# A change to a kernel

A Trainium2 kernel in raw Bass. Each change is traced through the code before it is run; then its result is given, and at the end why.

## The inputs

From the reference program:

~~~python
kernel_name = 'mk_vit_tower_d2_tok_img256_r4_a0c09e'
~~~

The reference program's inputs, by name, type and shape:

~~~text
x: float32 [8, 3, 128, 128]
L0_tok_Wp: float32 [768, 64]
L0_tok_bp: float32 [64]
L0_tok_W1: float32 [2, 64]
L0_tok_b1: float32 [64]
L0_tok_W2: float32 [64, 64]
L0_tok_b2: float32 [64]
L0_attn_Wq: float32 [512, 64]
L0_attn_Wk: float32 [64, 64]
L0_attn_Wv: float32 [64, 64]
L0_attn_Wo: float32 [64, 512]
L0_ffn_attention_mask: float32 [8, 1, 1, 1024]
L0_ffn_wr: float32 [64, 1]
L0_ffn_br: float32 [1]
L0_ffn_w1: float32 [64, 256]
L0_ffn_b1: float32 [256]
L0_ffn_w2: float32 [256, 64]
L0_ffn_b2: float32 [64]
L1_attn_edge_index: int32 [2, 16384]
L1_attn_edge_attr: float32 [16384, 3]
L1_attn_Wq: float32 [64, 64]
L1_attn_bq: float32 [64]
L1_attn_Wk: float32 [64, 64]
L1_attn_bk: float32 [64]
L1_attn_Wv: float32 [64, 64]
L1_attn_bv: float32 [64]
L1_attn_Wo: float32 [64, 64]
L1_attn_bo: float32 [64]
L1_attn_We: float32 [3, 8]
L1_attn_be: float32 [8]
L1_ffn_router_w: float32 [8, 64]
L1_ffn_w1: float32 [8, 64, 64]
L1_ffn_b1: float32 [8, 64]
L1_ffn_w2: float32 [8, 64, 64]
L1_ffn_b2: float32 [8, 64]
~~~

## The kernel

This version passes the check below. Parts that the changes do not touch are left out, as marked.

~~~python
import numpy as np
import concourse.bass as bass
from concourse import mybir
from contextlib import ExitStack
P = 128
BATCH, CH, SIDE, PATCH = 8, 3, 128, 16
NP = SIDE // PATCH
TOK = NP * NP
D = 64
HEADS = 8
HD = D // HEADS
EXPERTS = 8
HID = 4 * D
KX = CH * PATCH * PATCH // P
SC0 = 1.0 / float(np.sqrt(np.float32(8)))
SC0_INV = float(np.nextafter(np.float32(1) / np.float32(SC0), np.float32(4)))
FIELDS = {
    "wp": [("Wp", P, KX * D)],
    "pos": [("posW2", D + 2, D), ("posW1", 3, D), ("grid", 3, P)],
    "ident": [("ident", P, P), ("col_idx", P, 1), ("row_pow", P, 2)],
    "attn0": [("Wq0", P, 4 * D), ("Wk0", P, D), ("WoT", P, 4 * D)],
    "both": [("WvT", D, 2 * D), ("w1f", D, HID), ("wr", D, 1), ("Wq1", D, 2 * P), ("Wk1", D, 2 * P), ("Wv1", D, D)],
# ... lines 23 to 30 left out
TWICE = ("both", "expert")
def width(group):
    return sum(n for _, _, n in FIELDS[group])
def vit_tower(nc, I, packs, out):
    fp32 = mybir.dt.float32
# ... lines 36 to 38 left out
    ALU = mybir.AluOpType
    ACT = mybir.ActivationFunctionType
    X = mybir.AxisListType.X
    NT = BATCH * TOK
    SLOTS = NT // P
    HALF = NT // 2
    EDGES = I["L1_attn_edge_index"].shape[1]
    ROWE = EDGES // P
    KSEL = max(1, TOK // 2) - 1
    EPS = 1e-5
    WARM = 12
    EXPO = 127
    ABSENT = D * EXPO
    ctx = ExitStack()
    with ctx:
        def sb(name, shape, dt=fp32):
            return ctx.enter_context(nc.sbuf_tensor(name, shape, dt))
        def sem(name):
            return ctx.enter_context(nc.semaphore(name))
        pack = {g: sb(f"pack_{g}", [P, width(g)]) for g in FIELDS}
        at = {}
        for g, fields in FIELDS.items():
            o = 0
            for name, parts, n in fields:
                at[name] = pack[g][0:P if g in TWICE else parts, o:o + n]
                o += n
        Wp = at["Wp"].rearrange("k (q d) -> k q d", d=D)
        posW2, posW1, grid = at["posW2"], at["posW1"], at["grid"]
        ident = at["ident"]
        Wq0 = at["Wq0"].rearrange("p (k c) -> p k c", c=D)
        Wk0, WvT, col_idx, row_pow_f = at["Wk0"], at["WvT"], at["col_idx"], at["row_pow"]
        WoT = at["WoT"].rearrange("p (q d) -> p q d", d=D)
        w1f, b2f, ones_row, wr, br, b1f = at["w1f"], at["b2f"], at["ones_row"], at["wr"], at["br"], at["b1f"]
        w2f = at["w2f"].rearrange("p (k d) -> p k d", d=D)
        eye2, earlier = at["eye2"], at["earlier"]
        WqP = at["Wq1"].rearrange("d (g n) -> d g n", g=2)
        WkP = at["Wk1"].rearrange("d (g n) -> d g n", g=2)
        Wv1, Wo1, bv_rep, bo_rep, WeB, bq1, bk1 = (at[n] for n in ("Wv1", "Wo1", "bv_rep", "bo_rep", "We", "bq1", "bk1"))
        rwT, b2e, b1e = at["rwT"], at["b2e"], at["b1e"]
        w1e = at["w1e"].rearrange("d (e f) -> d e f", f=D)
        w2e = at["w2e"].rearrange("p (q d) -> p q d", d=D)
        earlier8 = at["earlier8"].rearrange("p (e f) -> p e f", e=EXPERTS)
        Xt = sb("Xt", [P, 2, KX, HALF])
        warm = sb("warm", [P, 512], bf16)
        iota16 = sb("iota16", [P, 16, P], bf16)
# ... lines 84 to 91 left out
        G = sb("G", [P, HEADS, D])
# ... lines 93 to 103 left out
        kbias = sb("kbias", [P, 2, TOK])
        wsum = sb("wsum", [P, KX + 1])
        wmean = sb("wmean", [P, KX + 1])
        Wpc = sb("Wpc", [P, KX, D])
        posc = sb("posc", [D + 2, D])
        meanT = sb("meanT", [P, HALF])
        hM = sb("hM", [P, HALF])
# ... lines 111 to 145 left out
        ET = sb("ET", [P, SLOTS, 4, P])
# ... lines 147 to 167 left out
        psum = ctx.enter_context(nc.psum_tensor("psum", [P, 8, 512], fp32))
        B = [psum[:, i, :] for i in range(8)]
        in_ids, in_wp, in_pos, in_ident, in_attn0, in_both, in_mid, in_expert, in_moe = (
            sem(f"in_{n}") for n in ("ids", "wp", "pos", "ident", "attn0", "both", "mid", "expert", "moe"))
        in_x = [sem(f"in_x{i}") for i in range(2)]
        in_attr, out_done = sem("in_attr"), sem("out_done")
        s_warm, const_edge, const_l1, const_moe = (sem(n) for n in ("warm_ready", "const_edge", "const_l1", "const_moe"))
        s_blk, s_centre = sem("mean64_ready"), sem("centre_ready")
        s_posh, s_posh_ev, s_g, s_g_ev, s_bq = sem("posh_ps"), sem("posh_ready"), sem("g_ps"), sem("g_ready"), sem("bq_scaled")
        s_hot, s_expo, s_expo_ev = sem("onehot_ready"), sem("expo_ps"), sem("expo_read")
        s_key, s_keyT = sem("key_ready"), sem("keyT_ps")
        s_edge, s_attrT, s_attrT_ev = sem("edge_ready"), sem("attrT_ps"), sem("attrT_ready")
        s_eb, s_biasP, s_kb, s_kb_ev = sem("edgebias_ps"), sem("biasP_ready"), sem("kbias_ps"), sem("kbias_ready")
        s_wsum, s_wpc, s_wmean = sem("weight_sums"), sem("weights_centred"), sem("weight_means")
        s_hm, s_hm_ev = sem("token_mean_ps"), sem("token_mean_ready")
        s_h, s_hc, s_sq, s_var, s_lv, s_rs, s_x = (sem("h_ready"), sem("centred_ps"), sem("square_ready"), sem("variance_ps"),
# ... lines 184 to 191 left out
        s_m0, s_m0_ev, s_o0 = sem("mix0_ps"), sem("mix0_ready"), sem("attn0_ps")
        s_wr, s_hid, s_gelu, s_y = sem("weights_ps"), sem("hid_ps"), sem("gelu_ready"), sem("ffn_ps")
        s_cmp, s_rank, s_gate, s_yg, s_res = (sem("ahead_ready"), sem("rank_ps"), sem("gate_ready"), sem("gated_ready"),
                                              sem("residual_ready"))
        s_h2, s_woc, s_boc, s_boc_ev = sem("h2_ready"), sem("wo1_centred"), sem("bias_col_ps"), sem("bias_col_ready")
        s_vec = sem("vector_step")
        s_q1, s_q1_ev, s_k1, s_k1_ev = sem("q1_ps"), sem("q1_ready"), sem("k1_ps"), sem("k1_ready")
        s_v1, s_v1_ev = sem("v1_ps"), sem("v1_ready")
        s_sc1, s_mx1, s_sub1, s_exp1 = sem("scores1_ps"), sem("max1_done"), sem("shifted1"), sem("exp1_done")
# ... lines 201 to 212 left out
        def bc(ap, axis, n):
            u = ap.unsqueeze(axis)
            shape = list(u.shape)
            shape[axis] = n
            return u.broadcast_to(shape)
        @block.sync
        def _(sp):
            def load(dst, src, s):
                sp.dma_start(dst, src).then_inc(s, 16)
# ... lines 222 to 235 left out
        def _(pool):
            gp = nc.gpsimd
            gp.iota(iota16[:, :, :], [[1, 16], [0, P]], base=0, channel_multiplier=0,
                    allow_small_or_imprecise_dtypes=True).then_inc(const_edge, 1)
            gp.memset(mean64[:, :], 0.0).then_inc(s_blk, 1)
            pool.wait_ge(s_blk, 1)
            for c in range(2):
                half = slice(c * D, (c + 1) * D)
                gp.memset(mean64[half, half], 1.0 / D).then_inc(s_blk, 1)
                pool.wait_ge(s_blk, c + 2)
            gp.memset(eps[:, :], EPS).then_inc(s_blk, 1)
            pool.wait_ge(in_ident, 16)
            gp.tensor_copy(row_pow[:, :], row_pow_f).then_inc(const_edge, 1)
# ... lines 249 to 257 left out
            pool.wait_ge(s_wsum, 3)
            gp.tensor_scalar(wmean[:, 0:KX], wsum[:, 0:KX], 1.0 / D, None, ALU.mult).then_inc(s_wmean, 1)
            gp.tensor_scalar(wmean[0:D + 2, KX:KX + 1], wsum[0:D + 2, KX:KX + 1], 1.0 / D, None, ALU.mult).then_inc(s_wmean, 1)
            def scaled_Wo(s, u, ready):
                pool.wait_ge(s_rinv, ready)
                gp.tensor_tensor(WoS[:, s, 4 * u:4 * u + 4, :].rearrange("p (b n) d -> p b n d", b=2),
                                 bc(WoT[:, 2 * u:2 * u + 2, :], 1, 2),
                                 bc(top0[:, 2, s, 4 * u:4 * u + 4].rearrange("p (b n) -> p b n", b=2), 3, D),
                                 ALU.mult).then_inc(s_wos, 1)
# ... lines 267 to 287 left out
            pool.wait_ge(in_moe, 16)
            gp.tensor_copy(sel3[:, :, :].rearrange("k q m -> k (q m)"), at["sel3"]).then_inc(const_moe, 1)
            gp.tensor_scalar(bar[:, :, :], earlier8, -2e-38, None, ALU.mult).then_inc(s_bar, 1)
            pool.wait_ge(s_yg, 1)
# ... lines 292 to 300 left out
        def _(act):
            sc = nc.scalar
            act.dma_start(ids[:, :], I["L1_attn_edge_index"][1, :].rearrange("(p e) -> p e", p=P)).then_inc(in_ids, 16)
            act.dma_start(pack["pos"][0:D + 2, :], packs["pos"][0:D + 2, :]).then_inc(in_pos, 16)
            act.dma_start(pack["ident"][:, :], packs["ident"]).then_inc(in_ident, 16)
            sc.preload_act_table_set("natural_log_exp_and_others")
            def deviation(k):
                HC, V = ((B[1], B[2]), (B[7], B[0]), (B[0], B[1]), (B[6], B[1]))[k]
                act.wait_ge(s_hc, k + 1)
                if k == 3:
                    act.wait_ge(s_boc_ev, 1)
                    sc.activation(sq[k][:, :], HC[:, 0:HALF], ACT.Square, bias=bo_col[:, 1:2]).then_inc(s_sq, 1)
                else:
                    sc.activation(sq[k][:, :], HC[:, 0:HALF], ACT.Square).then_inc(s_sq, 1)
                if k == 0:
                    sc.activation(hT[0][:, :], HC[:, 0:HALF], ACT.Copy).then_inc(s_h, 1)
                act.wait_ge(s_blk, 4)
                act.wait_ge(s_var, k + 1)
                sc.activation(lv[k][:, :], V[:, 0:HALF], ACT.Ln, bias=eps[:, 0:1]).then_inc(s_lv, 1)
# ... lines 320 to 330 left out
            def mixed(s):
                act.wait_ge(s_m0, s + 1)
                sc.activation(M0[:, s, :], B[2 * s][:, 0:D], ACT.Copy).then_inc(s_m0_ev, 1)
# ... lines 334 to 355 left out
            for k in range(2):
                act.wait_ge(s_hid, k + 1)
                sc.activation(hid[:, k, :].rearrange("p (c t) -> p c t", c=2), psum[:, 4 * k:4 * k + 2, 0:HALF],
                              ACT.Gelu_apprx_tanh, bias=b1f[:, k:k + 1]).then_inc(s_gelu, 1)
            sc.preload_act_table_set("natural_log_exp_and_others")
            deviation(2)
# ... lines 362 to 368 left out
            def exp1(s):
                act.wait_ge(s_sub1, s + 1)
                sc.activation(E1[:, s, :, :], E1[:, s, :, :], ACT.Exp).then_inc(s_exp1, 1)
            def et_copy(s):
                act.wait_ge(s_et, s + 1)
                bank = B[2 + s % 2]
                sc.activation(ET[:, s, :, :].rearrange("p q n -> p (q n)"), bank[:, :], ACT.Copy).then_inc(s_et_ev_a, 1)
            exp1(0)
            exp1(1)
# ... lines 378 to 382 left out
            for c in range(2):
                act.wait_ge(s_ctxT, c + 1)
                bank = (B[7], B[0])[c]
                sc.activation(ctxT[:, c * HALF:(c + 1) * HALF], bank[0:D, 0:HALF], ACT.Copy).then_inc(s_ctxT_ev, 1)
            deviation(3)
            sc.preload_act_table(ACT.Gelu)
            act.wait_ge(in_moe, 16)
            for q in range(4):
                if q == 2:
                    act.wait_ge(s_lgd, 1)
                    sc.activation(lgt[:, :, :], lgd[:, :, :], ACT.Tanh, scale=0.5).then_inc(s_lgt, 1)
                act.wait_ge(s_eh, q // 2 + 1)
                first, at_ = 4 + q // 2 * 2, q % 2 * HALF
                sc.activation(ge[:, q, :].rearrange("p (c t) -> p c t", c=2), psum[:, first:first + 2, at_:at_ + HALF],
                              ACT.Gelu, bias=b1e[:, q:q + 1]).then_inc(s_eg, 1)
            act.wait_ge(s_ct, 1)
            sc.activation(combT[:, :], B[2][0:EXPERTS, :], ACT.Copy).then_inc(s_ct_ev, 1)
            act.wait_ge(s_fin, 1)
            sc.activation(yT[:, 0, :], B[0][:, 0:P], ACT.Identity, bias=bo_col[:, 0:1]).then_inc(s_yT_a, 1)
            act.wait_ge(s_yR, 1)
            sc.activation(h4_v[:, 0, :, :], B[2][:, 0:P].rearrange("p (c d) -> p c d", c=2), ACT.Copy).then_inc(s_out_a, 1)
            act.wait_ge(s_out_v, 1)
            act.dma_start(out_v[1], h4_v[:, 1, :, :]).then_inc(out_done, 16)
        @block.vector
        def _(dve):
            ve = nc.vector
            step = [0]
            def link(ins):
                step[0] += 1
                ins.then_inc(s_vec, 1)
                dve.wait_ge(s_vec, step[0])
            ve.memset(warm[:, :], 0.0).then_inc(s_warm, 1)
            ve.memset(posh[D:D + 2, :], 1.0).then_inc(s_warm, 1)
            dve.wait_ge(in_ids, 16)
            link(ve.tensor_scalar(idf[:, 0, :], ids[:, :], 0.0, float(TOK), ALU.is_lt, ALU.mult))
            link(ve.tensor_tensor(idf[:, 1, :], ids[:, :], idf[:, 0, :], ALU.add))
            link(ve.tensor_scalar(idf[:, 2, :], idf[:, 1, :], float(TOK), -1.0, ALU.min, ALU.max))
            for k in range(4):
                ins = ve.tensor_scalar(idb[:, k, :], idf[:, 2, :], float(-16 * k), None, ALU.add)
            link(ins)
            dve.wait_ge(const_edge, 1)
            def hot(k):
                ve.tensor_tensor(onehot[:, 16 * k:16 * k + 16, :], bc(idb[:, k, :], 1, 16), iota16[:, :, :],
                                 ALU.is_equal).then_inc(s_hot, 1)
            def centred(dst, src, sums, n):
                ve.tensor_reduce(sums, src, X, ALU.add).then_inc(s_wsum, 1)
                dve.wait_ge(s_wsum, n)
                ve.scalar_tensor_tensor(dst, bc(sums, len(src.shape) - 1, D), -1.0 / D, src, ALU.mult, ALU.add).then_inc(s_wpc, 1)
            dve.wait_ge(in_wp, 16)
            centred(Wpc[:, 0:2, :], Wp[:, 0:2, :], wsum[:, 0:2], 1)
            centred(Wpc[:, 2:KX, :], Wp[:, 2:KX, :], wsum[:, 2:KX], 2)
            dve.wait_ge(in_pos, 16)
            centred(posc[:, :].unsqueeze(1), posW2.unsqueeze(1), wsum[0:D + 2, KX:KX + 1], 3)
            hot(0)
            hot(1)
            hot(2)
            hot(3)
            dve.wait_ge(in_ident, 16)
            dve.wait_ge(s_blk, 3)
            ve.tensor_tensor(centre[:, :], ident, mean64[:, :], ALU.subtract).then_inc(s_centre, 1)
            def normal(k):
                HC = (B[1], B[7], B[0])[k]
                dve.wait_ge(s_hc, k + 1)
                dve.wait_ge(s_rs, k + 1)
                ve.tensor_tensor(xC[k][:, :], HC[:, 0:HALF], rs[k][:, :], ALU.mult).then_inc(s_x, 1)
            dve.wait_ge(s_g, 1)
            ve.tensor_copy(G[:, 0:HEADS:2, :], B[6][:, 0:256].rearrange("p (q c) -> p q c", c=D)).then_inc(s_g_ev, 1)
            ve.tensor_copy(G[:, 1:HEADS:2, :], B[5][:, 0:256].rearrange("p (q c) -> p q c", c=D)).then_inc(s_g_ev, 1)
            normal(0)
            for c in range(2):
                there, here = slice(c * D, (c + 1) * D), slice((1 - c) * D, (2 - c) * D)
                ve.tensor_tensor(xS[there, :], B[1][here, 0:HALF], rs[0][here, :], ALU.mult).then_inc(s_xs, 1)
            for u in range(2):
                dve.wait_ge(s_q0, 2 * u + 2)
                ve.tensor_copy(q0[:, 1, :, 2 * u:2 * u + 2, :].rearrange("p b q t -> p q b t"),
                               B[6 + u][:, :].rearrange("p (q b t) -> p q b t", q=2, b=4)).then_inc(s_q0_v, 1)
                if u == 0:
                    dve.wait_ge(s_expo, 4)
                    ve.tensor_scalar(expo[:, :, :], B[0][:, 0:2 * TOK].bitcast(i32).rearrange("p (j u) -> p j u", u=2),
                                     23, None, ALU.logical_shift_right).then_inc(s_expo_ev, 1)
            def softmax0_max(s):
                S = psum[:, 2 * s:2 * s + 2, 0:HALF].rearrange("p m (q t) -> p m q t", t=TOK)
                dve.wait_ge(s_sc0, s + 1)
                ve.tensor_reduce(top0[:, 0, s, :].rearrange("p (m q) -> p m q", m=2), S, X, ALU.max,
                                 negate=True).then_inc(s_mx0, 1)
            def softmax0_sum(s, heads, done):
                ve.tensor_reduce(top0[:, 1, s, heads], E0[:, s, heads, :], X, ALU.add).then_inc(s_sum0, 1)
                dve.wait_ge(s_sum0, done)
                ve.reciprocal(top0[:, 2, s, heads], top0[:, 1, s, heads]).then_inc(s_rinv, 1)
            softmax0_max(0)
            dve.wait_ge(s_mx0, 1)
            ve.tensor_scalar(shift[:, :], top0[:, 0, 0, :], SC0, None, ALU.mult).then_inc(s_shift, 1)
            softmax0_max(1)
            softmax0_max(2)
            for u in range(2):
# ... lines 478 to 502 left out
            link(ve.tensor_scalar(edge[:, 1:2], edge[:, 0:1], float(ABSENT), None, ALU.is_ge))
            link(ve.tensor_scalar(edge_u[:, 0:1], edge[:, 0:1], float(-ABSENT), 0.0, ALU.add, ALU.max))
            dve.sem_inc(s_edge, 1)
            dve.wait_ge(in_mid, 16)
            ve.tensor_reduce(row_sum[:, 0:1], Wo1, X, ALU.add).then_inc(s_woc, 1)
            ve.tensor_reduce(row_sum[0:1, 1:2], bo_rep[0:1, :], X, ALU.add).then_inc(s_woc, 1)
            dve.wait_ge(s_woc, 2)
            ve.scalar_tensor_tensor(Wo1c[:, :], row_sum[:, 0:1].broadcast_to([D, D]), -1.0 / D, Wo1, ALU.mult, ALU.add).then_inc(s_woc, 1)
            ve.scalar_tensor_tensor(bo1c[:, :], row_sum[0:1, 1:2].broadcast_to([1, D]), -1.0 / D, bo_rep[0:1, :], ALU.mult,
                                    ALU.add).then_inc(s_woc, 1)
            dve.wait_ge(s_boc, 1)
            ve.tensor_copy(bo_col[:, :], B[2][:, HALF:HALF + 2]).then_inc(s_boc_ev, 1)
            normal(1)
            dve.wait_ge(s_wr, 1)
            dve.wait_ge(in_mid, 16)
            W = B[2][:, 0:HALF].rearrange("p (b n) -> p b n", n=TOK)
            link(ve.scalar_tensor_tensor(wdiag[:, :, :], W, br, bc(eye2, 1, 4), ALU.add, ALU.mult))
            link(ve.tensor_reduce(wcol[:, :], wdiag[:, :, :], X, ALU.add))
            link(ve.scalar_tensor_tensor(gap[:, :, :], W, br, bc(wcol[:, :], 2, TOK), ALU.add, ALU.subtract))
            dve.wait_ge(s_gbar, 1)
            ve.tensor_tensor(ahead_h[:, :, :], gap[:, :, :], bc(gate_bar[:, :], 1, 4), ALU.is_gt).then_inc(s_cmp, 1)
            link(ve.tensor_scalar(wB[:, :, :].rearrange("p b n -> p (b n)"), B[2][:, 0:HALF], br, None, ALU.add))
            dve.wait_ge(s_rank, 1)
            ve.scalar_tensor_tensor(gateB[:, :], B[5][:, 0:HALF], float(TOK - 1 - KSEL), wB[:, :, :].rearrange("p b n -> p (b n)"),
                                    ALU.is_gt, ALU.mult).then_inc(s_gate, 1)
            dve.wait_ge(s_gate, 1)
            dve.wait_ge(s_y, 1)
            ve.tensor_tensor(yG[:, :], B[6][:, 0:HALF], gateB[:, :], ALU.mult).then_inc(s_yg, 1)
            dve.wait_ge(s_attrT, 1)
            ve.tensor_copy(attrT[:, :], B[7][0:4, 0:TOK]).then_inc(s_attrT_ev, 1)
            dve.wait_ge(s_eb, 1)
            dve.wait_ge(const_l1, 2)
            ve.tensor_scalar(biasP[:, :, :].rearrange("j g (h k) -> j g h k", h=4)[:, :, :, HD:HD + 1].rearrange("j g h k -> j g (h k)"),
                             B[7][0:TOK, D:D + HEADS].rearrange("j (g h) -> j g h", g=2), edge[:, 1:2], None, ALU.mult).then_inc(s_biasP, 1)
            dve.wait_ge(s_kb, 1)
            for g in range(2):
                ins = ve.tensor_scalar(kbias[:, g, :], B[7][:, g * TOK:(g + 1) * TOK], bk1[:, g:g + 1],
                                       None, ALU.add)
            ins.then_inc(s_kb_ev, 1)
            normal(2)
            dve.wait_ge(s_kb_ev, 1)
            for c in range(2):
                dve.wait_ge(s_k1, c + 3)
                if c == 1:
                    dve.wait_ge(s_q1, 3)
                    dve.wait_ge(s_bq, 1)
                    ve.tensor_scalar(qT1[:, 1, 0:HALF], B[3][:, 0:HALF], SC0, bq_scaled[:, 1:2], ALU.mult,
                                     ALU.add).then_inc(s_q1_v, 1)
                for g in range(2):
                    ve.tensor_tensor(kT1[:, g, c * HALF:(c + 1) * HALF].rearrange("p (b n) -> p b n", n=TOK),
                                     B[5 + 2 * c][:, g * HALF:(g + 1) * HALF].rearrange("p (b n) -> p b n", n=TOK),
                                     bc(kbias[:, g, :], 1, 4), ALU.add).then_inc(s_k1_ev, 1)
            dve.wait_ge(const_l1, 6)
            def softmax1_shift(s):
                c, j = s // 2, s % 2
                S = psum[:, 4 * c:4 * c + 4, j * P:(j + 1) * P].rearrange("p q (g t) -> p q g t", t=TOK)
                top = top1[:, s, :].rearrange("p (q g) -> p q g", g=2)
                dve.wait_ge(s_sc1, c + 1)
                ve.tensor_reduce(top, S, X, ALU.max).then_inc(s_mx1, 1)
                dve.wait_ge(s_mx1, s + 1)
                ve.tensor_tensor(E1[:, s, :, :].rearrange("p (q g) t -> p q g t", g=2), S, bc(top, 3, TOK),
                                 ALU.subtract).then_inc(s_sub1, 1)
            for s in range(SLOTS):
                softmax1_shift(s)
            dve.wait_ge(s_v1, 2)
            for u in range(2):
                half = slice(u * TOK, (u + 1) * TOK)
                ins = ve.tensor_tensor(vB[half, :, :, u * (HD + 1):u * (HD + 1) + HD].rearrange("p (c b) q k -> p c b q k", c=2),
                                       psum[half, 0:2, 0:HALF].rearrange("p c (b q k) -> p c b q k", b=4, k=HD)[:, :, :, 4 * u:4 * u + 4, :],
                                       bc(bc(bv_rep[half, :].rearrange("p (q k) -> p q k", k=HD)[:, 4 * u:4 * u + 4, :], 1, 4), 1, 2),
                                       ALU.add)
            ins.then_inc(s_v1_ev, 1)
            dve.wait_ge(s_et, 4)
            ve.tensor_copy(ET[:, 3, :, :].rearrange("p q n -> p (q n)"), B[3][:, :]).then_inc(s_et_ev_v, 1)
            for c in range(2):
                sl = slice(2 * c, 2 * c + 2)
                C = (B[4], B[5])[c][:, 0:2 * HEADS * (HD + 1)].rearrange("p (s q k) -> p s q k", s=2, k=HD + 1)
                dve.wait_ge(s_av, c + 1)
                link(ve.reciprocal(rden[:, sl, :], C[:, :, :, HD]))
                for g in range(2):
                    ins = ve.tensor_tensor(ctxn[:, sl, 32 * g:32 * g + 32].rearrange("p s (q k) -> p s q k", k=HD),
                                           C[:, :, g:HEADS:2, 0:HD], bc(rden[:, sl, g:HEADS:2], 3, HD), ALU.mult)
                ins.then_inc(s_ctx, 1)
            dve.wait_ge(s_hc, 4)
            dve.wait_ge(s_boc_ev, 1)
            dve.wait_ge(s_rs, 4)
            ve.scalar_tensor_tensor(xC[3][:, :], B[6][:, 0:HALF], bo_col[:, 1:2], rs[3][:, :], ALU.add, ALU.mult).then_inc(s_x, 1)
            dve.wait_ge(s_lg, 1)
            link(ve.tensor_copy(lg[:, :, :].rearrange("p s e -> p (s e)"), B[2][:, 0:SLOTS * EXPERTS]))
            dve.wait_ge(in_moe, 16)
            other = bc(lg[:, :, :], 2, EXPERTS)
            own = bc(lg[:, :, :], 3, EXPERTS)
            bt = [better[:, n, :, :].rearrange("p (s e) f -> p s e f", e=EXPERTS) for n in range(2)]
# ... lines 596 to 616 left out
            for q in range(4):
                dve.wait_ge(s_eg, q + 1)
                dve.wait_ge(s_cr, q + 1)
                parts = [tile.rearrange("p (c s t) -> p c s t", c=2, s=2)
                         for tile in (gs[:, q, :], ge[:, q, :], B[4 + q])]
                for js in (slice(0, 2),) if q < 3 else (slice(0, 1), slice(1, 2)):
                    o, i, w = (tile[:, :, js, :] for tile in parts)
                    ve.tensor_tensor(o, i, w, ALU.mult).then_inc(s_gs, 1)
            dve.wait_ge(s_fin, 2)
            ve.tensor_scalar(yT[:, 1, :], B[1][:, 0:P], bo_col[:, 0:1], None, ALU.add).then_inc(s_yT_v, 1)
            dve.wait_ge(s_yR, 2)
            ve.tensor_copy(h4_v[:, 1, :, :], B[3][:, 0:P].rearrange("p (c d) -> p c d", c=2)).then_inc(s_out_v, 1)
        @block.tensor
        def _(pe):
            mm = nc.tensor.matmul
            rows = [slice(c * D, (c + 1) * D) for c in range(2)]
            def tr(o, i, n):
                return nc.tensor.transpose(o, i, ident[0:n, 0:n])
            def keep_clock(bank, n):
                for _ in range(n):
                    mm(B[bank][:, :], lhsT=warm[:, 0:P], rhs=warm[:, :], start=True, stop=True)
            pe.wait_ge(s_warm, 1)
            keep_clock(1, WARM - 2)
            def embed(q):
                for c in range(2):
                    ins = mm(B[1][rows[c], 0:HALF], lhsT=Wpc[:, q, :], rhs=Xt[:, c, q, :], start=False, stop=(q == KX - 1))
                return ins
            def last_rows(k):
                pe.wait_ge(s_hot, k + 1)
                pe.wait_ge(const_edge, 2)
                for j in range(16 * k, 16 * k + 16):
                    ins = mm(B[0][:, 2 * j:2 * j + 2], lhsT=onehot[:, j, :], rhs=row_pow[:, :], start=True, stop=True)
                ins.then_inc(s_expo, 1)
            def head_products(k):
                for c in range(2):
                    mm(B[6][rows[c], k * D:(k + 1) * D], lhsT=Wq0[0:D, k, :], rhs=Wk0[0:D, :], start=True, stop=True)
                    ins = mm(B[5][rows[c], k * D:(k + 1) * D], lhsT=Wq0[D:P, k, :], rhs=Wk0[D:P, :], start=True, stop=True)
                return ins
            def token_mean(q):
                pe.wait_ge(s_wmean, 1)
                for c in range(2):
                    ins = mm(B[3][rows[c], 0:HALF], lhsT=wmean[:, q:q + 1].broadcast_to([P, D]), rhs=Xt[:, c, q, :],
                             start=False, stop=(q == KX - 1), skip_group_check=True)
                return ins
            pe.wait_ge(in_pos, 16)
            mm(B[4][0:D, 0:P], lhsT=posW1, rhs=grid, start=True, stop=True).then_inc(s_posh, 1)
            pe.wait_ge(s_wpc, 3)
            pe.wait_ge(s_posh_ev, 1)
            pe.wait_ge(s_warm, 2)
            for c in range(2):
                mm(B[1][rows[c], 0:HALF], lhsT=posc[:, :], rhs=bc(posh[:, :], 1, 2), start=True, stop=False)
            keep_clock(3, 1)
            pe.wait_ge(in_x[0], 16)
            for q in range(4):
                embed(q)
            last_rows(0)
            pe.wait_ge(in_x[1], 16)
            embed(4)
            embed(5).then_inc(s_hc, 1)
            pe.wait_ge(in_attn0, 16)
            head_products(0)
            head_products(1)
            pe.wait_ge(s_sq, 1)
            mm(B[2][:, 0:HALF], lhsT=mean64[:, :], rhs=sq[0][:, :], start=True, stop=True).then_inc(s_var, 1)
            head_products(2)
            head_products(3).then_inc(s_g, 1)
            last_rows(1)
            last_rows(2)
            pe.wait_ge(s_x, 1)
            pe.wait_ge(s_g_ev, 2)
            for u in range(2):
                for n in range(2):
                    hp = 2 * u + n
                    for c in range(2):
                        ins = mm(B[4 + 2 * c + u][:, n * HALF:(n + 1) * HALF], lhsT=G[rows[c], 2 * hp:2 * hp + 2, :],
                                 rhs=xC[0][rows[c], :], start=True, stop=True)
                        if n == 1:
                            ins.then_inc(s_q0, 1)
            pe.wait_ge(in_both, 32)
            pe.wait_ge(s_lv, 1)
            for c in range(2):
                ins = mm(B[2 + c][:, 0:HALF], lhsT=WvT[rows[c], :], rhs=xC[0][rows[c], :], start=True, stop=True)
            ins.then_inc(s_v0, 1)
            last_rows(3)
            def scores0(s):
                c, j = s // 2, s % 2
                for n in range(2):
                    if c == 0:
                        pe.wait_ge(s_q0_a, n + 1)
                    else:
                        pe.wait_ge(s_q0_v, n + 1)
                    for b in range(2):
                        tok = slice((2 * j + b) * TOK, (2 * j + b + 1) * TOK)
                        col = (2 * b + n) * TOK
                        for m in range(2):
                            ins = mm(B[2 * s + m][:, col:col + TOK], lhsT=q0[rows[m], c, 2 * j + b, 2 * n:2 * n + 2, :],
                                     rhs=(xC[0] if m == c else xS)[rows[m], tok], start=(n == 0 and b == 0),
                                     stop=(s == 0 and n == 1 and b == 1), skip_group_check=True)
                ins.then_inc(s_sc0, 1)
            def shift0(s):
                pe.wait_ge(s_mx0, s + 1)
                for m in range(2):
                    ins = mm(B[2 * s + m][:, 0:HALF], lhsT=ident, rhs=bc(top0[:, 0, s, 4 * m:4 * m + 4], 2, TOK),
                             start=False, stop=True, skip_group_check=True)
                ins.then_inc(s_sub0, 1)
            def mix0(s):
                c, j = s // 2, s % 2
                pe.wait_ge(s_wos, (2, 4, 5, 6)[s])
                if s == 2:
                    pe.wait_ge(s_wosa, 1)
# ... lines 727 to 734 left out
            def out0(s):
                c, j = s // 2, s % 2
                pe.wait_ge(s_m0_ev, s + 1)
                pe.wait_ge(s_v0_ev, 1)
                pe.wait_ge(s_exp0, 2)
                for b in range(2):
                    tok = slice((2 * j + b) * TOK, (2 * j + b + 1) * TOK)
                    ins = mm(B[1 + 4 * b][rows[c], j * TOK:(j + 1) * TOK], lhsT=M0[rows[b], s, :], rhs=v0[rows[b], c, tok],
                             start=True, stop=True)
                ins.then_inc(s_o0, 1)
# ... lines 745 to 754 left out
            pe.wait_ge(s_exp0h, 2)
            keep_clock(0, 1)
            mix0(0)
            pe.wait_ge(s_exp0, 1)
            pe.wait_ge(s_wmean, 2)
            for c in range(2):
                mm(B[3][rows[c], 0:HALF], lhsT=wmean[0:D + 2, KX:KX + 1].broadcast_to([D + 2, D]), rhs=bc(posh[:, :], 1, 2),
                   start=True, stop=False, skip_group_check=True)
            mix0(1)
            out0(0)
            mix0(2)
            out0(1)
            mix0(3)
            out0(2)
            out0(3)
            pe.wait_ge(s_key, 1)
            tr(B[2][0:TOK, 0:P], last[:, 0, :], P).then_inc(s_keyT, 1)
            token_mean(0)
            pe.wait_ge(s_centre, 1)
            pe.wait_ge(s_h, 2)
            mm(B[7][:, 0:HALF], lhsT=centre[:, :], rhs=hT[1][:, :], start=True, stop=True).then_inc(s_hc, 1)
            token_mean(1)
            pe.wait_ge(s_sq, 2)
            mm(B[0][:, 0:HALF], lhsT=mean64[:, :], rhs=sq[1][:, :], start=True, stop=True).then_inc(s_var, 1)
            pe.wait_ge(in_mid, 16)
            for c in range(2):
                mm(B[6][rows[c], 0:HALF], lhsT=b2f, rhs=bc(ones_row, 1, 2), start=True, stop=False)
            pe.wait_ge(s_woc, 4)
            for n, row in enumerate((bo_rep[0:1, :], bo1c[:, :])):
                for c in range(2):
                    ins = mm(B[2][rows[c], HALF + n:HALF + n + 1], lhsT=row, rhs=ones_row[:, 0:1], start=True, stop=True)
            ins.then_inc(s_boc, 1)
            token_mean(2)
            pe.wait_ge(s_edge, 1)
            pe.wait_ge(s_boc_ev, 1)
            pe.wait_ge(s_x, 2)
            for c in range(2):
                ins = mm(B[2][rows[c], 0:HALF], lhsT=wr[rows[c], :].broadcast_to([D, D]), rhs=xC[1][rows[c], :],
                         start=True, stop=True)
            ins.then_inc(s_wr, 1)
            for k in range(2):
                for c in range(2):
                    ins = mm(B[4 * k + c][:, 0:HALF], lhsT=w1f[rows[c], k * P:(k + 1) * P],
                             rhs=xC[1][rows[c], :], start=True, stop=True)
                ins.then_inc(s_hid, 1)
            pe.wait_ge(in_attr, 16)
            pe.wait_ge(const_l1, 3)
            tr(B[7][0:4, 0:TOK], attr[:, :], TOK).then_inc(s_attrT, 1)
            token_mean(3)
            for k in range(2):
                pe.wait_ge(s_gelu, k + 1)
                for c in range(2):
                    ins = mm(B[6][rows[c], 0:HALF], lhsT=w2f[:, k, :], rhs=hid[:, k, c * HALF:(c + 1) * HALF], start=False,
                             stop=(k == 1))
            ins.then_inc(s_y, 1)
            pe.wait_ge(const_l1, 1)
            pe.wait_ge(s_cmp, 1)
            for c in range(2):
                ins = mm(B[5][rows[c], 0:HALF], lhsT=ones_h[rows[c], :], rhs=ahead_h[rows[c], :, :].rearrange("p b n -> p (b n)"),
                         start=True, stop=True)
            ins.then_inc(s_rank, 1)
            pe.wait_ge(s_res, 1)
            mm(B[0][:, 0:HALF], lhsT=centre[:, :], rhs=resT[:, :], start=True, stop=False)
            pe.wait_ge(s_yg, 1)
            mm(B[0][:, 0:HALF], lhsT=centre[:, :], rhs=yG[:, :], start=False, stop=True).then_inc(s_hc, 1)
            pe.wait_ge(s_attrT_ev, 1)
            mm(B[7][0:TOK, D:D + HEADS], lhsT=attrT[:, :], rhs=WeB, start=True, stop=True).then_inc(s_eb, 1)
            keep_clock(2, 1)
            pe.wait_ge(s_sq, 3)
            mm(B[1][:, 0:HALF], lhsT=mean64[:, :], rhs=sq[2][:, :], start=True, stop=True).then_inc(s_var, 1)
            pe.wait_ge(s_biasP, 1)
            for g in range(2):
                ins = mm(B[7][:, g * TOK:(g + 1) * TOK], lhsT=biasP[:, g, :], rhs=ident[0:TOK, 0:TOK],
                         start=True, stop=True)
            ins.then_inc(s_kb, 1)
            token_mean(4)
            token_mean(5).then_inc(s_hm, 1)
            pe.wait_ge(s_x, 3)
            pe.wait_ge(s_kb_ev, 1)
            for W, first, done in ((WkP, 5, s_k1), (WqP, 4, s_q1)):
                for g in range(2):
                    for c in range(2):
                        if first == 4 and c == 0 and g == 1:
                            pe.wait_ge(s_hm_ev, 1)
                        bank, at = (3, 0) if first == 4 and c == 0 and g == 1 else (first + 2 * c, g * HALF)
                        mm(B[bank][:, at:at + HALF], lhsT=W[rows[c], g, :], rhs=xC[2][rows[c], :],
                           start=True, stop=True).then_inc(done, 1)
            def scores1(c):
                pe.wait_ge(s_q1_ev, 2 * c + 1)
                pe.wait_ge(s_q1_v, 1)
                pe.wait_ge(s_k1_ev, 2 * c + 2)
                for j in range(2):
                    for g in range(2):
                        col = (2 * j + g) * TOK
                        for hh in range(4):
                            rows_ = slice(32 * hh, 32 * hh + HD + 1)
                            for b in range(2):
                                tok = c * HALF + j * P + b * TOK
                                ins = mm(B[4 * c + hh][b * D:(b + 1) * D, col:col + TOK], lhsT=qT1[rows_, g, tok:tok + TOK],
                                         rhs=kT1[rows_, g, tok:tok + TOK], start=True, stop=True)
                ins.then_inc(s_sc1, 1)
            def values1(c):
                pe.wait_ge(s_sub1, 2)
                for b in range(4):
                    for u in range(2):
                        ins = mm(B[c][rows[u], b * D:(b + 1) * D], lhsT=xC[2][rows[c], b * TOK:(b + 1) * TOK],
                                 rhs=Wv1[rows[c], :], start=True, stop=True)
                ins.then_inc(s_v1, 1)
            def probsT(s):
                pe.wait_ge(s_exp1, s + 1)
                bank = B[2 + s % 2]
                for q in range(4):
                    ins = tr(bank[:, q * P:(q + 1) * P], E1[:, s, 2 * q:2 * q + 2, :], P)
                ins.then_inc(s_et, 1)
            def context(c):
                for j in range(2):
                    s = 2 * c + j
                    if s < 3:
                        pe.wait_ge(s_et_ev_a, s + 1)
                    else:
                        pe.wait_ge(s_et_ev_v, 1)
                    for q in range(4):
                        for b in range(2):
                            col = (j * 4 + q) * 2 * (HD + 1)
                            ins = mm((B[4], B[5])[c][b * D:(b + 1) * D, col:col + 2 * (HD + 1)],
                                     lhsT=ET[:, s, q, b * TOK:(b + 1) * TOK], rhs=vB[:, 2 * s + b, q, :], start=True, stop=True)
                ins.then_inc(s_av, 1)
            scores1(0)
            pe.wait_ge(s_k1_ev, 4)
            pe.wait_ge(s_q1_ev, 3)
            keep_clock(4, 6)
            scores1(1)
            pe.wait_ge(s_sub1, 2)
            probsT(0)
            keep_clock(3, 2)
            probsT(1)
            values1(0)
            values1(1)
            pe.wait_ge(s_et_ev_a, 1)
            keep_clock(2, 1)
            probsT(2)
            pe.wait_ge(s_sub1, 4)
# ... lines 897 to 903 left out
            for c in range(2):
# ... lines 905 to 908 left out
                if c == 0:
                    keep_clock(3, 2)
            keep_clock(3, 1)
            for c in range(2):
                pe.wait_ge(s_ctxT_ev, c + 1)
                ins = mm(B[6][rows[c], 0:HALF], lhsT=Wo1c[:, :], rhs=ctxT[:, c * HALF:(c + 1) * HALF], start=False, stop=True,
                         skip_group_check=True)
            ins.then_inc(s_hc, 1)
            keep_clock(3, 2)
            pe.wait_ge(s_sq, 4)
            mm(B[1][:, 0:HALF], lhsT=mean64[:, :], rhs=sq[3][:, :], start=True, stop=True).then_inc(s_var, 1)
            keep_clock(2, 5)
            pe.wait_ge(s_rwb, 3)
            pe.wait_ge(s_x, 4)
# ... lines 923 to 933 left out
            Y = (B[0], B[1])
            blocks = [slice(j * P, (j + 1) * P) for j in range(2)]
            pe.wait_ge(s_res3, 1)
            for j in range(2):
                mm(Y[j][:, 0:P], lhsT=ident, rhs=resT3[:, blocks[j]], start=True, stop=False, skip_group_check=True)
                for c in range(2):
                    mm(Y[j][rows[c], 0:P], lhsT=Wo1, rhs=ctxT[:, c * HALF + j * P:c * HALF + (j + 1) * P], start=False, stop=False,
                       skip_group_check=True)
            keep_clock(3, 1)
            pe.wait_ge(s_comb, 5)
            pe.wait_ge(const_moe, 2)
# ... lines 945 to 962 left out
            for q in range(4):
                for j in range(2):
                    pe.wait_ge(s_gs, q + 1 if q < 3 else 4 + j)
                    for c in range(2):
                        ins = mm(Y[j][rows[c], 0:P], lhsT=w2e[:, q, :], rhs=gs[:, q, c * HALF + j * P:c * HALF + (j + 1) * P],
# ... lines 968 to 974 left out
_OUTS = [((8, 64, 64), 'float32')]
def kernel(**inputs):
# ... lines 977 to 981 left out
    I = {name: _np.asarray(value) for name, value in inputs.items()}
    f4 = _np.float32
    def blocks(a, axis):
        a = _np.moveaxis(a, axis, -1)
        o = _np.zeros(a.shape[:-1] + (2, 4, 32), f4)
        o[..., :HD] = a.reshape(a.shape[:-1] + (2, 4, HD))
        return o.reshape(a.shape[:-1] + (2, P))
    n = _np.arange(NP, dtype=f4) / f4(NP - 1)
    t = _np.arange(P) % TOK
    grid = _np.stack([_np.tile(_np.repeat(n, NP), 2), _np.tile(_np.tile(n, NP), 2), _np.ones(P, f4)])
# ... lines 992 to 1001 left out
    sel3[_np.arange(3 * EXPERTS), _np.tile(e8, 3)] = 1
    wo = I["L0_attn_Wo"].reshape(D, TOK, 2, 2, 2)
    fields = {
        "Wp": I["L0_tok_Wp"].reshape(KX, P, D).transpose(1, 0, 2),
        "posW2": _np.concatenate([I["L0_tok_W2"], I["L0_tok_b2"][None], I["L0_tok_bp"][None]]),
        "posW1": _np.concatenate([I["L0_tok_W1"], I["L0_tok_b1"][None]]),
        "grid": grid,
# ... lines 1009 to 1049 left out
    x = I["x"].reshape(2, 4, CH, NP, PATCH, NP, PATCH)
    x = x.transpose(2, 4, 6, 0, 1, 3, 5).reshape(KX, P, 2, 4 * TOK)
    arrays["x"] = _np.ascontiguousarray(x.transpose(1, 2, 0, 3))
    packs = {}
    for name in list(arrays):
        a = arrays.pop(name)
        arrays[f"in_{name}_dram"] = a
        packs[name] = nc.dram_tensor(f"in_{name}_dram", a.shape, _mybir.dt.from_np(a.dtype), kind="ExternalInput").ap()
    args = {}
    for name in ("L1_attn_edge_index", "L1_attn_edge_attr"):
        a = _np.ascontiguousarray(I[name])
        arrays[f"in_{name}_dram"] = a
        args[name] = nc.dram_tensor(f"in_{name}_dram", a.shape, _mybir.dt.from_np(a.dtype), kind="ExternalInput").ap()
    outs = []
    for i, (shape, dtype) in enumerate(_OUTS):
        dt = _mybir.dt.from_np(_np.dtype(dtype))
        outs.append(nc.dram_tensor(f"out_{i}_dram", shape, dt, kind="ExternalOutput").ap())
    vit_tower(nc, args, packs, outs[0])
    r = _run(nc, [arrays], core_ids=[0])
    return r.results[0]["out_0_dram"]
~~~

## The check

Each version is built for the chip and then run in the instruction-level simulator with its race detector on. The run must end, and the outputs must be finite and agree with the reference within bounds. A version can fail by a data race, a semaphore race, a deadlock, NaN or inf, wrong values, a read of memory that it has not written, or a refusal by the build. The simulator fills memory that was never written with NaN and refuses most reads of bytes that still belong to an earlier tile. The race detector takes semaphore waits and drains, with what follows from them, as order. Queue order serves between TensorE's matmuls and transposes, except in the row-tile case below; on another engine it does not order a compute instruction's write after an earlier compute instruction's read, whatever the distance. It also counts as data races, when nothing orders them, two engines on one PSUM bank and 32-partition quadrant, reads included; two matmuls from different row tiles of one tiling mode into one bank and quadrant; and two Pool instructions in which different Q7 cores both read or both write the same 16 partitions, the cores being counted from each operand's start partition. A wait on an engine's compute instruction covers its earlier compute instructions. Most reads of SBUF or PSUM bytes last written under another tensor's name are refused, padding included.

## Change 1, to the kernel above

~~~diff
--- before.py
+++ after.py
@@ -428,11 +428,11 @@
                 ve.tensor_reduce(sums, src, X, ALU.add).then_inc(s_wsum, 1)
                 dve.wait_ge(s_wsum, n)
                 ve.scalar_tensor_tensor(dst, bc(sums, len(src.shape) - 1, D), -1.0 / D, src, ALU.mult, ALU.add).then_inc(s_wpc, 1)
+            dve.wait_ge(in_pos, 16)
+            centred(posc[:, :].unsqueeze(1), posW2.unsqueeze(1), wsum[0:D + 2, KX:KX + 1], 1)
             dve.wait_ge(in_wp, 16)
-            centred(Wpc[:, 0:2, :], Wp[:, 0:2, :], wsum[:, 0:2], 1)
-            centred(Wpc[:, 2:KX, :], Wp[:, 2:KX, :], wsum[:, 2:KX], 2)
-            dve.wait_ge(in_pos, 16)
-            centred(posc[:, :].unsqueeze(1), posW2.unsqueeze(1), wsum[0:D + 2, KX:KX + 1], 3)
+            centred(Wpc[:, 0:2, :], Wp[:, 0:2, :], wsum[:, 0:2], 2)
+            centred(Wpc[:, 2:KX, :], Wp[:, 2:KX, :], wsum[:, 2:KX], 3)
             hot(0)
             hot(1)
             hot(2)
@@ -542,13 +542,13 @@
             normal(2)
             dve.wait_ge(s_kb_ev, 1)
             for c in range(2):
-                dve.wait_ge(s_k1, c + 3)
                 if c == 1:
                     dve.wait_ge(s_q1, 3)
                     dve.wait_ge(s_bq, 1)
                     ve.tensor_scalar(qT1[:, 1, 0:HALF], B[3][:, 0:HALF], SC0, bq_scaled[:, 1:2], ALU.mult,
                                      ALU.add).then_inc(s_q1_v, 1)
                 for g in range(2):
+                    dve.wait_ge(s_k1, 2 * g + c + 1)
                     ve.tensor_tensor(kT1[:, g, c * HALF:(c + 1) * HALF].rearrange("p (b n) -> p b n", n=TOK),
                                      B[5 + 2 * c][:, g * HALF:(g + 1) * HALF].rearrange("p (b n) -> p b n", n=TOK),
                                      bc(kbias[:, g, :], 1, 4), ALU.add).then_inc(s_k1_ev, 1)
@@ -660,28 +660,28 @@
                 return ins
             pe.wait_ge(in_pos, 16)
             mm(B[4][0:D, 0:P], lhsT=posW1, rhs=grid, start=True, stop=True).then_inc(s_posh, 1)
-            pe.wait_ge(s_wpc, 3)
+            pe.wait_ge(s_wpc, 1)
             pe.wait_ge(s_posh_ev, 1)
             pe.wait_ge(s_warm, 2)
             for c in range(2):
                 mm(B[1][rows[c], 0:HALF], lhsT=posc[:, :], rhs=bc(posh[:, :], 1, 2), start=True, stop=False)
-            keep_clock(3, 1)
+            pe.wait_ge(s_wpc, 3)
             pe.wait_ge(in_x[0], 16)
             for q in range(4):
                 embed(q)
-            last_rows(0)
             pe.wait_ge(in_x[1], 16)
             embed(4)
             embed(5).then_inc(s_hc, 1)
             pe.wait_ge(in_attn0, 16)
             head_products(0)
             head_products(1)
+            pe.wait_ge(s_blk, 3)
             pe.wait_ge(s_sq, 1)
             mm(B[2][:, 0:HALF], lhsT=mean64[:, :], rhs=sq[0][:, :], start=True, stop=True).then_inc(s_var, 1)
             head_products(2)
             head_products(3).then_inc(s_g, 1)
-            last_rows(1)
-            last_rows(2)
+            for k in range(3):
+                last_rows(k)
             pe.wait_ge(s_x, 1)
             pe.wait_ge(s_g_ev, 2)
             for u in range(2):
@@ -801,18 +801,21 @@
             pe.wait_ge(const_l1, 3)
             tr(B[7][0:4, 0:TOK], attr[:, :], TOK).then_inc(s_attrT, 1)
             token_mean(3)
-            for k in range(2):
+            def ffn_out(k):
                 pe.wait_ge(s_gelu, k + 1)
                 for c in range(2):
                     ins = mm(B[6][rows[c], 0:HALF], lhsT=w2f[:, k, :], rhs=hid[:, k, c * HALF:(c + 1) * HALF], start=False,
                              stop=(k == 1))
-            ins.then_inc(s_y, 1)
+                return ins
+            ffn_out(0)
             pe.wait_ge(const_l1, 1)
             pe.wait_ge(s_cmp, 1)
+            pe.wait_ge(s_gelu, 2)
             for c in range(2):
                 ins = mm(B[5][rows[c], 0:HALF], lhsT=ones_h[rows[c], :], rhs=ahead_h[rows[c], :, :].rearrange("p b n -> p (b n)"),
                          start=True, stop=True)
             ins.then_inc(s_rank, 1)
+            ffn_out(1).then_inc(s_y, 1)
             pe.wait_ge(s_res, 1)
             mm(B[0][:, 0:HALF], lhsT=centre[:, :], rhs=resT[:, :], start=True, stop=False)
             pe.wait_ge(s_yg, 1)
~~~

### Trace

1. Hunks in diff order.
- Hunk 1: the vector stream now centres `posc` first, then the two parts of `Wpc`. It touches `wsum`, `Wpc`, `posc`, `s_wsum`, `s_wpc`, `in_pos`, `in_wp`.
- Hunk 2: the wait on `s_k1` moves inside the `g` loop, from `c + 3` to `2 * g + c + 1`. It touches banks 5 and 7, `kT1`, `s_k1_ev`.
- Hunk 3: the tensor stream waits `s_wpc` 1 before the `posc` matmuls and 3 before `embed`. A `keep_clock(3, 1)` goes (bank 3), `last_rows(0)` moves behind `head_products(3)` (bank 0, `s_expo`), and a wait `s_blk` 3 is added before the `mean64` matmul.
- Hunk 4: the feed-forward output is split. `ffn_out(0)`, then the rank matmuls (bank 5) behind a new wait `s_gelu` 2, then `ffn_out(1)` (bank 6) carrying `s_y`.

2. Hunk 1, counts. `centred` does `tensor_reduce(...).then_inc(s_wsum, 1)`, then `dve.wait_ge(s_wsum, n)`, then the `scalar_tensor_tensor` with `s_wpc` +1. The calls now carry n = 1 (`posc`), 2 (`Wpc` 0:2), 3 (`Wpc` 2:KX). Each reduce raises the value to its own n, so each read of the sums follows its reduce. KX = 3*256/128 = 6, so the sums land in columns 6, 0:2 and 2:6, which are disjoint. The pool stream waits `s_wsum` 3 and reads columns 0:6 and 6:7; all three reduces are in by then, whatever their order.

3. Hunk 1, inputs. Does each source have its load behind it? `posW2` lies in `pack["pos"]` and `wait_ge(in_pos, 16)` now stands before the first call. `Wp` has `wait_ge(in_wp, 16)` before the second. Neither load is shown to depend on the vector stream, so no circular wait arises here.

4. Hunk 3, the `posc` matmuls. `pe.wait_ge(s_wpc, 1)` must mean `posc` is written. The first `s_wpc` increment now belongs to `posc`, so it does. `rhs` is `posh`, guarded by `s_posh_ev` 1 and `s_warm` 2, both kept. `embed(0)` reads `Wpc[:, 0, :]` after `pe.wait_ge(s_wpc, 3)`, when both parts are complete.

5. Hunk 3, the removed `keep_clock(3, 1)`. It wrote bank 3 with `start=True`. Does anything rely on those bytes or bits? The next printed bank 3 write is the value matmul `mm(B[2 + c][:, 0:HALF], ...)` with `start=True` for c = 1. No printed reader needs the warm product.

6. Hunk 3, the moved `last_rows(0)`. Its waits were `s_hot` 1 and `const_edge` 2. Which later reads leaned on them? The `mean64` matmul is one: `const_edge` 2 comes from the pool's `row_pow` copy, issued after the `mean64` memsets and their waits. With it gone, the order comes from the new `pe.wait_ge(s_blk, 3)`. The pool increments are 1 (whole memset), 2 and 3 (the two halves), and 4 for `eps`, so 3 covers both halves. The wait closes that loss.

7. The matmuls between the old and new place are `embed(4)`, `embed(5)`, `head_products` and `mean64`; besides the tensor `mean64` of step 6 they read `Xt`, `Wpc`, `Wq0`, `Wk0`, `sq[0]`. These have `in_x[1]`, `s_wpc` 3, `in_attn0` and `s_sq` 1. The moved call writes bank 0, columns 0 to 31, and the vector read `B[0][:, 0:2 * TOK]` waits `s_expo` 4. The four `last_rows` calls still give 4. `deviation(0)` uses banks 1 and 2, not 0, so no meeting there.

8. Hunk 2, producer order. The loop is `for W, first, done in ((WkP, 5, s_k1), ...)`, then `for g`, then `for c`. With HALF = 256 the key matmuls run:
- g 0, c 0: bank 5, columns 0:256, `s_k1` = 1.
- g 0, c 1: bank 7, columns 0:256, `s_k1` = 2.
- g 1, c 0: bank 5, columns 256:512, `s_k1` = 3.
- g 1, c 1: bank 7, columns 256:512, `s_k1` = 4.
The formula `2 * g + c + 1` gives exactly these numbers, so every read has its own columns written. Data values are therefore sound.

9. Hunk 2, the bank. The vector stream at c 0, g 0 waits `s_k1` 1 and reads `B[5][:, 0:256]` on all 128 partitions. The third matmul writes `B[5][:, 256:512]`, also all 128 partitions since the lhsT `W[rows[c], g, :]` has 128 columns. Does anything hold the third matmul until that read ends? The only wait in the producer loop is `if first == 4 and c == 0 and g == 1: pe.wait_ge(s_hm_ev, 1)`, which belongs to the query pass. In the key pass there is no wait between the four matmuls. Does anything hold the read until the third? At c 0 the only waits are `s_kb_ev` 1 (reached earlier) and `s_k1` 1. So neither order exists. The Trainium skill's PSUM page states that a TensorE write and a VectorE read on one bank and quadrant collide even at disjoint columns, and the check counts it.

10. The old wait for c 0 was `c + 3` = 3, which covered both bank 5 matmuls; that is the protection taken away. The other trips: c 0, g 1 waits 3, after both bank 5 writes. For c 1, `dve.wait_ge(s_q1, 3)` comes after all four key matmuls in the tensor queue, so bank 7 is quiet. At c 0 the query pass does not write bank 5 either. The conflict is the one first trip, and two matmuls stand between release and finish of the third, so the accesses are close in time as well as unordered.

11. Hunk 4. `hid` k = 1 wrote banks 4 and 5, and the scalar engine's Gelu reads `psum[:, 4:6, 0:HALF]`. The rank matmuls overwrite bank 5, and `pe.wait_ge(s_gelu, 2)` keeps them behind that read. `ffn_out(1)` writes bank 6 while the vector `gateB` read uses bank 5, so the banks differ. `yG` reads bank 6 after `s_y` 1, which `ffn_out(1)` carries last. The rank chain needs `s_cmp`, which comes before the `s_rank` wait in the vector stream, and Gelu waits only `s_hid` in the printed lines; no cycle is seen.

12. Weighing. Hunks 1, 3 and 4 replace the order they remove. Hunk 2 leaves bank 5 read by the vector engine and written by the tensor engine with nothing between them on any schedule, and a race detector needs only the missing order. Nothing earlier fails in the printed lines. The forecast is a data race on PSUM bank 5 at the first `kT1` add.

Verdict before the run: it fails with a data race (chance of passing: 4 in 100).

### Result

The version failed with a data race.

~~~text
PsumBankConflict: PSUM bank conflict (core 0): DVE READ(psum) and the earlier PE WRITE(psum) both use PSUM bank 5, partitions 0-31, and nothing orders them: the earlier instruction is PE instruction #241 and engine DVE is only synchronized with PE instructions through #239.
Prior Instruction I-818 :  PE Matmult out=[dt.float32@psum_set+2816:[[4096, 128], [1, 256]]] in=[dt.float32@xC2_set:[[256, 64], [1, 256]], dt.float32@pack_both_set+769:[[961, 64], [1, 128]]] start_tensor_calc=True stop_tensor_calc=True tile_size=(64, 128) tile_position=(0, 0)  update:S[k1_ps]++1
Current Instruction I-398 : DVE TensorTensor wait:S[k1_ps]>=1 out=[dt.float32@kT1_set:[[1024, 128], [1, 256]]] in=[dt.float32@psum_set+2560:[[4096, 128], [1, 256]], dt.float32@kbias_set:[[128, 128], [0, 4], [1, 64]]] op=AluOpType.add  update:S[k1_ready]++1
~~~

## Trying a fix

Step 9 found it. PE #241 (I-818, offset 2816 = bank 5, column 256) is the third key matmul. DVE I-398 reads offset 2560, column 0, behind `k1_ps` 1, which reaches only #239. The threshold must again cover both matmuls of a bank.

~~~diff
--- before.py
+++ after.py
@@ -549,5 +549,5 @@
                                      ALU.add).then_inc(s_q1_v, 1)
                 for g in range(2):
-                    dve.wait_ge(s_k1, 2 * g + c + 1)
+                    dve.wait_ge(s_k1, c + 3)
                     ve.tensor_tensor(kT1[:, g, c * HALF:(c + 1) * HALF].rearrange("p (b n) -> p b n", n=TOK),
                                      B[5 + 2 * c][:, g * HALF:(g + 1) * HALF].rearrange("p (b n) -> p b n", n=TOK),
~~~

For c = 0 the value 3 covers both bank 5 matmuls, and for c = 1 the value 4 covers both of bank 7, so neither bank is written during its adds. The producer reaches 4 without needing these adds, so no deadlock arises. The second trip of `g` repeats a satisfied wait. The remaining risk is a fault in hunks 1, 3 or 4 that the stopped run hid; their printed counts and bank uses hold, which makes a pass likely. Chance of passing: 93 in 100.

The patched version passed the check.

The pass confirms the restored order in bank 5; the patched version was not run on a chip. The patch cures the race, but hunk 2 keeps only its moved line: the earlier start of the first `kT1` add is given up. "The threshold must again cover" is too strong: a tensor wait on `s_k1_ev` 1 before the third key matmul would also order them. Hunks 1, 3 and 4 passed together, none alone.

## Why change 1 failed

The deciding rule, from the check and the Trainium skill's PSUM page, is that engines must be ordered per bank and 32-partition quadrant, disjoint columns included. Before the change, the one wait ahead of the `g` loop, `dve.wait_ge(s_k1, c + 3)`, supplied that order.

A chip would be exposed too: the page reports `PSUM_COLLISION` and wrong data for such overlaps. This kernel was not run on one.

The trace in hindsight. Steps 8 to 10 decided it, and they hold: the producer order, the missing wait before the third matmul, and the old threshold.

The patched version keeps hunks 1, 3 and 4 of the change and passes, which bears out in the simulator, for the three together, the closures in steps 2 to 7 and 11. Step 3 rested partly on the left-out load of `in_wp`. Step 11 read Gelu's waits from printed lines only, so its claim of no cycle was provisional until that pass.

To carry over. When a wait on matmul completions is lowered so that a vector read starts earlier, list every later matmul into the same PSUM bank and quadrants, other columns included, and find for each what holds it until the read ends, or what makes the read wait until it is done, as `dve.wait_ge(s_q1, 3)` does for bank 7.
